# A change to a kernel

A Trainium2 kernel in raw Bass. Each change is traced through the code before it is run; then its result is given, and at the end why.

## The inputs

From the reference program:

~~~python
kernel_name = 'mk_seq_preln_d1_jaxref_r4_8b9ab8'
~~~

The reference program's inputs, by name, type and shape:

~~~text
L0_attn_x: float32 [2, 1024, 512]
L0_attn_Wq: float32 [512, 64]
L0_attn_Wk: float32 [512, 64]
L0_attn_Wv: float32 [512, 128]
L0_attn_Wo: float32 [128, 512]
L0_attn_Wb: float32 [512, 64]
L0_attn_bb: float32 [64]
L0_attn_Wd: float32 [512, 64]
L0_attn_bd: float32 [64]
L0_ffn_w1: float32 [1408, 512]
L0_ffn_w2: float32 [1408, 512]
L0_ffn_w3: float32 [512, 1408]
~~~

## The kernel

This version passes the check below. Parts that the changes do not touch are left out, as marked.

~~~python
import concourse.bass as bass
from concourse import mybir
from contextlib import ExitStack
class Steps:
    def __init__(self):
        self.n = 0
    def next(self):
        self.n += 1
        return self.n
def build_gated_delta_ternary_ffn(nc, x, Wq, Wk, Wv, Wo, Wb, bb, Wd, bd, w1, w2, w3, out):
    f32, f16, u32 = mybir.dt.float32, mybir.dt.float16, mybir.dt.uint32
    ALU, ACT, AX = mybir.AluOpType, mybir.ActivationFunctionType, mybir.AxisListType
    B, T, D = x.shape
    K, V, H = Wq.shape[1], Wv.shape[1], w1.shape[0]
    P = 128
    C = T // P
    DT, HT = D // P, H // P
    G = C // 2
    NL = 7
    FRONT = C - 2
    LN_EPS, Q_EPS = 1e-5, 1e-8
    WN = HT * D
    QU = 4
    SL = WN // QU
# ... lines 25 to 33 left out
    with ctx:
# ... lines 35 to 38 left out
        def sem(name):
            return ctx.enter_context(nc.semaphore(name))
        x_sb = sb("x_sb", [P, B, C, D])
        XT = DT * 512
        w_nat = sb("w_nat", [P, 3 * WN + XT])
        nat = [w_nat[:, at:at + WN] for at in (0, WN + XT, 2 * WN + XT)]
        w12T, w3T = sb("w12T", [P, 2 * DT, H], f16), sb("w3T", [P, HT, D], f16)
# ... lines 46 to 48 left out
        wo = sb("wo", [P, D])
        bias = sb("bias", [P, 2])
        store = sb("store", [P, C, 6 * P])
        X = sb("X", [P, NL, 2 * P])
        tot = sb("tot", [P, 2, P])
        tmk = sb("tmk", [P, 2, 2 * 2 * P])
        xn = sb("xn", [P, 2, B, D])
# ... lines 56 to 59 left out
        mv, mv2 = sb("mv", [P, C, B, 2]), sb("mv2", [P, C, B, 2])
        rs0, rs1 = sb("rs0", [P, 2 * C, B]), sb("rs1", [P, 2 * C, 2, B])
        rs, rs2 = sb("rs", [P, C, B]), sb("rs2", [P, C, B])
# ... lines 63 to 65 left out
        ones = sb("ones", [P, P])
        mask = sb("mask", [P, NL, P // 2])
        sc = sb("sc", [P, B, P])
        abs_part = sb("abs_part", [P, 3, QU])
        abs_sum = sb("abs_sum", [P, 3])
        thr = sb("thr", [P, 2, 3])
        under12 = sb("under12", [P, 2, D], f16)
        q12 = sb("q12", [P, QS, 2, D], f16)
        spare = xn[:, 0, :, :].rearrange("p b d -> p (b d)").bitcast(f16).rearrange("p (s d) -> p s d", d=D)
        q3, under3 = spare[:, 0:QS, :], spare[:, QS, :]
        GT = sb("GT", [P, P])
        S = sb("S", [P, V])
        oT = sb("oT", [P, B, P])
# ... lines 79 to 97 stand in the diff
        pab = [lev[:, b * 512:(b + 1) * 512] for b in range(B)]
        pco = [oc[:, b * 512:(b + 1) * 512] for b in range(B)]
        gt_at, upd_at = oc[:, 512 + P:512 + 2 * P], lev[:, 0:P]
        x_in = [sem(f"x_in{c}") for c in range(C)]
# ... lines 102 to 108 stand in the diff
        xn0_ready, xn1_ready = sem("xn0_ready"), sem("xn1_ready")
        tile_T = sem("tile_T")
        xnT0_ready, xnT1_ready = sem("xnT0_ready"), sem("xnT1_ready")
        proj_done, v_done, v_stored = sem("proj_done"), sem("v_done"), sem("v_stored")
# ... lines 113 to 120 stand in the diff
        factors_ready, chain_ready, levels_done = sem("factors_ready"), sem("chain_ready"), sem("levels_done")
        scores_ready, gt_ready, o_done = sem("scores_ready"), sem("gt_ready"), sem("o_done")
        state_ready, oT_ready, attn_done = sem("state_ready"), sem("oT_ready"), sem("attn_done")
        stats2_ready, rstd2_ready, xn2_ready = sem("stats2_ready"), sem("rstd2_ready"), sem("xn2_ready")
        xhi_ready, xlo0_ready, xlo1_ready, xT_in = (sem("xhi_ready"), sem("xlo0_ready"), sem("xlo1_ready"),
                                                    sem("xT_in"))
        gate_done, up_done = sem("gate_done"), sem("up_done")
        sig_ready, hid_ready, hi_ready, lo_ready = (sem("sig_ready"), sem("hid_ready"), sem("hi_ready"),
                                                    sem("lo_ready"))
        down_done, y_ready, y_stored = sem("down_done"), sem("y_ready"), sem("y_stored")
        def kept(c, a, b):
            return store[:, c, a * P:b * P]
# ... lines 133 to 147 left out
        for l in range(NL):
            off.append(off[-1] + P // 2 ** (l + 1))
        def tot_of(c, l):
            return tot[:, c % 2, off[l - 1]:off[l]]
        def factors(c, l):
            n = P // 2 ** (l + 1)
# ... lines 154 to 160 stand in the diff
            return bank[b] if c < FRONT else pd
        def z_bank(c):
            return bank[2] if c < FRONT else pd
        def wo_bank(c, b):
            return bank[b] if c < 2 else pab[b]
        UNITS = HT + DT
        PE_AFTER = {"levels": (2, 8), "o": (4, 10), "wo": (5, 11)}
        DVE_AFTER = {"chain0": (0, 6), "chain1": (1, 7), "masks": (2, 8), "state": (4, 10),
                     "norm2": (5, 11), "apply": (6, 12), "xlo": (7, 13)}
        ACT_AFTER = {"gt": (2, 8), "oT": (4, 10), "xhi": (7, 13)}
        POOL_AFTER = {"fetch": (0, 3), "norm2": (6, 12), "xlo": (7, 13)}
# ... lines 172 to 181 stand in the diff
            return x_sb[:, b, c, :]
        def xT_tile(c, b):
            at = 2 * (c % 2) + b
            return xT[:, c // 2, :, :, at * P:(at + 1) * P].rearrange("p s t n -> p (s t) n")
        def tiles(ap):
            return ap.rearrange("p (t n) -> p t n", t=DT)
# ... lines 188 to 193 left out
        def _(sp_):
            def load_x(c):
                for b in range(B):
                    sp_.dma_start(x_sb[:, b, c, :], x_v[:, b, c, :]).then_inc(x_in[c], 16)
            def load_w(n, h):
# ... lines 199 to 202 left out
                else:
                    at = slice(2 * h, 2 * h + 2)
                    sp_.dma_start(nat[2].rearrange("p (t r) -> p t r", t=DT)[:, at, :], w3_v[:, at, :]
                                  ).then_inc(w_in[n][h], 16)
            load_x(0)
            for dst, w in ((wqk[:, :, 0:K], Wq), (wqk[:, :, K:2 * K], Wk), (wbd[:, :, 0:K], Wb),
# ... lines 209 to 230 stand in the diff
                for b in range(B):
                    sp_.wait_ge((xlo0_ready, xlo1_ready)[b], c + 1)
                    sp_.dma_start_transpose(xT_tile(c, b), xs[:, b, :, :].rearrange("p s n -> p (s n)")
                                            ).then_inc(xT_in, 16)
            def turn_w12(j):
                sp_.wait_ge(quantised12, j + 1)
                sp_.dma_start_transpose(w12T[:, :, j * P:(j + 1) * P],
                                        q12[:, j % QS, :, :].rearrange("p a n -> p (a n)")
                                        ).then_inc(w12_in[j % QS], 16)
            def turn_w3(j):
                sp_.wait_ge(quantised3, j + 1)
                sp_.dma_start_transpose(w3T[:, j, :].rearrange("p (t n) -> p t n", t=DT), q3[:, j % QS, :]
                                        ).then_inc(w3_in[j % QS], 16)
            def store_y(g, m):
                sp_.wait_ge(y_ready, 4 * g + m + 1)
                sp_.dma_start(out_v[:, m % 2, 2 * g + m // 2, :],
# ... lines 247 to 256 stand in the diff
                        for j in W12_AT.get(u, ()):
                            turn_w12(j)
                        for j in W3_AT.get(u, ()):
# ... lines 260 to 264 left out
                    if u >= HT:
                        store_y(g, u - HT)
            sp_.wait_ge(y_stored, 16 * 4 * G)
        @block.gpsimd
        def _(pool):
            st = Steps()
# ... lines 271 to 287 stand in the diff
                    link(nc.gpsimd.affine_select(out=m, in_=level(ones[:, 0:P // 2], l),
                                                     compare_op=ALU.is_ge, fill=0.0, base=0,
                                                     pattern=[[-2 * h, n], [0, h]], channel_multiplier=1))
                    nc.gpsimd.affine_select(out=m, in_=m, compare_op=ALU.is_gt, fill=0.0, base=h,
                                            pattern=[[2 * h, n], [0, h]], channel_multiplier=-1)
            def rstd(c, n, mv, rs, scale, after=None):
# ... lines 294 to 297 left out
                link(nc.gpsimd.tensor_tensor(rs1[:, n, 1, :], rs1[:, n, 0, :], ve[:, n, :], ALU.mult))
                link(nc.gpsimd.tensor_scalar(rs1[:, n, 0, :], rs1[:, n, 1, :], -0.5 * scale, 1.5 * scale,
                                             ALU.mult, ALU.add))
                return nc.gpsimd.tensor_tensor(rs[:, c, :], rs1[:, n, 0, :], rs0[:, n, :], ALU.mult)
            def norm(c):
                pool.wait_ge(stats_ready, c + 1)
# ... lines 304 to 314 stand in the diff
                pool.wait_ge(u_ready, c + 1)
                nc.gpsimd.tensor_tensor(s.sp[:, 0, :], s.u_1, s.e_d, ALU.subtract)
                link(nc.gpsimd.tensor_tensor(s.sp[:, 1, :], s.z_pos, s.z_ln, ALU.add))
                link(nc.gpsimd.tensor_tensor(s.sp[:, 1, :], s.sp[:, 1, :], s.sp[:, 0, :], ALU.subtract))
                nc.gpsimd.tensor_tensor(kept(c, 2, 3), s.sp[:, 1, :], s.zkd[:, 0, :], ALU.mult)
                nc.gpsimd.tensor_copy(kept(c, 0, 1), s.zqb[:, 0, :])
                pool.wait_ge(beta_ready, c + 1)
                nc.gpsimd.tensor_tensor(kept(c, 1, 2), s.zqb[:, 0, :], kept(c, 3, 4),
                                        ALU.mult).then_inc(stored, 1)
            def fetch(c):
# ... lines 325 to 327 left out
                for l in range(NL):
# ... lines 329 to 334 left out
                    turn = nc.gpsimd.tensor_copy(m[:, 1, :, 0], t[:, :, 1])
                    if l < NL - 1:
                        pool.wait_ge(pool_steps, st.next())
                turn.then_inc(factors_ready, 1)
            def norm2(c):
                pool.wait_ge(stats2_ready, c + 1)
                rstd(c, C + c, mv2, rs2, XS).then_inc(rstd2_ready, 1)
            def attn(s, c):
                if s == "fetch":
                    fetch(c)
                if s == "norm2":
                    norm2(c)
                if s == "xlo":
                    xlo(c)
            def xlo(c):
# ... lines 350 to 352 left out
                nc.gpsimd.tensor_tensor(xs[:, 0, 1, :], xn2[:, 0, :], xs[:, 0, 0, :],
                                        ALU.subtract).then_inc(xlo0_ready, 1)
            def low(n):
# ... lines 356 to 388 stand in the diff
                for s, k in stages(POOL_AFTER, u):
                    attn(s, 2 + k)
            for g in range(1, G - 1):
                fetch(2 * g + 2)
# ... lines 393 to 399 stand in the diff
                norm2(2 * g + 3)
                if g == TAIL_G:
                    gates(FRONT)
                xlo(2 * g + 3)
                if g == TAIL_G:
                    gates(FRONT + 1)
        @block.scalar
        def _(act):
            st = Steps()
            def link(ins):
                ins.then_inc(act_steps, 1)
                act.wait_ge(act_steps, st.next())
            nc.scalar.preload_act_table_set("natural_log_exp_and_others")
            def evacuate_T(c):
                act.wait_ge(tile_T, 2 * c + 1)
                if c > 1:
# ... lines 416 to 421 stand in the diff
                    act.wait_ge(tile_T, 2 * c - 3)
                nc.scalar.activation(xn[:, c % 2, 0, :], tile(c, 0), ACT.Identity, scale=rs[:, c, 0:1],
# ... lines 424 to 431 stand in the diff
                    nc.scalar.activation(s.zqb[half(b), :, :], z[0:K, :, b, :], ACT.Copy)
                    copied = nc.scalar.activation(s.zkd[half(b), :, :], z[K:2 * K, :, b, :], ACT.Copy)
                copied.then_inc(z_copied, 1)
            def exps(c):
                s = scratch(c)
                act.wait_ge(z_copied, c + 1)
                nc.scalar.activation(s.z_abs, s.zkd[:, 1, :], ACT.Abs, bias=bias[:, 1:2])
                nc.scalar.activation(s.z_pos, s.zkd[:, 1, :], ACT.Relu, bias=bias[:, 1:2])
                link(nc.scalar.activation(s.e_b, s.zqb[:, 1, :], ACT.Exp, scale=-1.0, bias=bias[:, 0:1]))
                link(nc.scalar.activation(s.e_d, s.z_abs, ACT.Exp, scale=-1.0))
                nc.scalar.activation(s.z_ln, s.e_d, ACT.Ln, bias=ones[:, 0:1]).then_inc(z_ready, 1)
            def absum(i):
                n, q = i // QU, i % QU
# ... lines 445 to 451 stand in the diff
                    act.wait_ge(levels_done, c + 1)
                    nc.scalar.activation(GT[:, :], gt_at, ACT.Copy).then_inc(gt_ready, 1)
                if s == "oT":
                    act.wait_ge(o_done, c + 1)
                    if c > 0:
                        act.wait_ge(attn_done, c)
                    nc.scalar.activation(oT[:, :, :], oc[:, :].rearrange("p (b n) -> p b n", b=B)[:, :, 0:P],
                                         ACT.Copy).then_inc(oT_ready, 1)
                if s == "xhi":
                    if c > 0:
                        act.wait_ge(xT_in, 16 * B * c)
# ... lines 463 to 513 stand in the diff
                if s == "turned0":
                    evacuate_T(c)
                if s == "zcopy":
                    zcopy(c)
                if s == "exps":
                    exps(c)
            def group(g):
                for u in range(UNITS):
                    if u < HT:
                        act.wait_ge(gate_done, g * HT + u + 1)
                        if g * HT + u > 1:
                            act.wait_ge(hid_ready, g * HT + u - 1)
                        nc.scalar.activation(sig[:, u % 2, :], bank[2 * u % 3][:, :], ACT.Sigmoid,
                                             scale=1.0 / XS).then_inc(sig_ready, 1)
                    if 1 <= u <= HT:
                        act.wait_ge(hid_ready, g * HT + u)
                        if u == 1 and g > 0:
# ... lines 531 to 536 stand in the diff
                    if g == TAIL_G:
                        for s, k in stages(ACT_TAIL, u):
                            tail(s, FRONT + k)
# ... lines 540 to 542 left out
        def _(dve):
            st = Steps()
            def link(ins):
                ins.then_inc(dve_steps, 1)
                dve.wait_ge(dve_steps, st.next())
            def statistics(c, stats, mv, out_sem):
# ... lines 549 to 551 left out
                link(done)
                carry_wait()
                for b in range(B):
                    done = nc.vector.bn_aggr(mv[:, c, b, :], stats[:, c, b, :])
                done.then_inc(out_sem, 1)
# ... lines 557 to 562 stand in the diff
                    dve.wait_ge(v_done, c - 1)
                nc.vector.tensor_copy(turned(c)[:, :, 1, :], tiles(t_bank(c, 1)[:, :])).then_inc(xnT1_ready, 1)
            def vcopy(c):
                dve.wait_ge(v_done, c + 1)
                nc.vector.tensor_copy(kept(c, 4, 6), pd[:, 0:B * V]).then_inc(v_stored, 1)
            def gates(c):
                s = scratch(c)
                dve.wait_ge(z_ready, c + 1)
# ... lines 571 to 585 stand in the diff
                for n in range(2):
                    low = nc.vector.tensor_scalar(under12[:, n, :], nat[n][:, j * D:(j + 1) * D],
                                                  thr[:, 1, n:n + 1], None, ALU.is_lt)
                link(low)
                if j >= QS:
                    dve.wait_ge(w12_in[j % QS], 16 * (j // QS))
                for n in range(2):
                    high = nc.vector.scalar_tensor_tensor(q12[:, j % QS, n, :], nat[n][:, j * D:(j + 1) * D],
                                                          thr[:, 0, n:n + 1], under12[:, n, :],
                                                          ALU.is_gt, ALU.subtract)
                high.then_inc(quantised12, 1)
            def quantise3(j):
# ... lines 598 to 603 left out
                nc.vector.scalar_tensor_tensor(tiles(q3[:, j % QS, :]), piece, thr[:, 0, 2:3],
                                               tiles(under3), ALU.is_gt,
                                               ALU.subtract).then_inc(quantised3, 1)
# ... lines 607 to 617 left out
            def attn(s, c):
                if s == "chain0":
                    dve.wait_ge(factors_ready, c + 1)
                    dve.wait_ge(stored, c + 1)
# ... lines 622 to 648 left out
                if s == "norm2":
# ... lines 650 to 652 left out
                    done.then_inc(resid_ready, 1)
                    dve.wait_ge(resid_ready, c + 1)
                    statistics(c, stats2, mv2, stats2_ready)
                if s == "apply":
# ... lines 657 to 661 left out
                    for b in range(B):
                        nc.vector.tensor_scalar(xn2[:, b, :], tile(c, b), mv2[:, c, b, 0:1], rs2[:, c, b:b + 1],
                                                ALU.subtract, ALU.mult).then_inc(xn2_ready, 1)
                if s == "xlo":
                    if c > 0:
                        dve.wait_ge(xT_in, 16 * B * c)
                    dve.wait_ge(xhi_ready, B * c + 2)
                    nc.vector.tensor_tensor(xs[:, 1, 1, :], xn2[:, 1, :], xs[:, 1, 0, :],
                                            ALU.subtract).then_inc(xlo1_ready, 1)
# ... lines 671 to 726 stand in the diff
                        dve.wait_ge(up_done, g * HT + u + 1)
                        dve.wait_ge(sig_ready, g * HT + u + 1)
                        if g * HT + u > 1:
                            dve.wait_ge(hi_ready, g * HT + u - 1)
                            dve.wait_ge(lo_ready, g * HT + u - 1)
                        nc.vector.scalar_tensor_tensor(hid32[:, u % 2, :], bank[(2 * u + 1) % 3][:, :],
                                                       HS / XS, sig[:, u % 2, :], ALU.mult,
                                                       ALU.mult).then_inc(hid_ready, 1)
                    if 1 <= u <= HT and g > 0:
                        dve.wait_ge(hi_ready, g * HT + u)
                        nc.vector.tensor_tensor(hid[:, 1, u - 1, :], hid32[:, (u - 1) % 2, :],
                                                hid[:, 0, u - 1, :], ALU.subtract).then_inc(lo_ready, 1)
                    if u >= HT:
                        m = u - HT
                        dve.wait_ge(down_done, g * DT + m + 1)
                        y = tile(2 * g + m // 2, m % 2)
                        nc.vector.scalar_tensor_tensor(y, bank[(2 * HT + m) % 3][:, :], 1.0 / HS, y, ALU.mult,
                                                       ALU.add).then_inc(y_ready, 1)
# ... lines 745 to 750 stand in the diff
                        for s, k in stages(DVE_AFTER, u):
                            attn(s, 2 * g + 2 + k)
                    if g == TAIL_G:
                        for s, k in stages(DVE_TAIL, u):
                            tail(s, FRONT + k)
# ... lines 756 to 758 left out
        def _(pe):
            pe.wait_ge(consts, 1)
            def transposes(c, b):
                pe.wait_ge((xn0_ready, xn1_ready)[b], c + 1)
                if c < FRONT:
                    if c > 0:
                        pe.wait_ge((xnT0_ready, xnT1_ready)[b], c)
                elif b == 0:
                    pe.wait_ge(v_stored, c)
                else:
                    pe.wait_ge(xnT0_ready, c + 1)
                for t in range(DT):
                    done = nc.tensor.transpose(t_bank(c, b)[:, t * P:(t + 1) * P], xn[:, c % 2, b, t * P:(t + 1) * P],
                                               ident[:, :])
                done.then_inc(tile_T, 1)
            def project_z(c):
                pe.wait_ge(xnT0_ready, c + 1)
                pe.wait_ge(xnT1_ready, c + 1)
                if c > 0:
                    pe.wait_ge(z_copied, c)
                for a, w in enumerate((wqk, wbd)):
                    for t in range(DT):
                        done = nc.tensor.matmul(z_bank(c)[:, a * 256:(a + 1) * 256], w[:, t, :],
                                                turned(c)[:, t, :, :], start=t == 0, stop=t == DT - 1)
                done.then_inc(proj_done, 1)
            def project_v(c):
                if c > 0:
                    pe.wait_ge(v_stored, c)
                if c >= FRONT:
                    pe.wait_ge(z_copied, c + 1)
                for b in range(B):
                    for t in range(DT):
# ... lines 791 to 802 stand in the diff
                    if c > 0:
                        pe.wait_ge(state_ready, c)
                        pe.wait_ge(oT_ready, c)
                        if c > 2:
                            pe.wait_ge(resid_ready, c)
                    for l in range(NL):
# ... lines 809 to 814 left out
                    nc.tensor.transpose(gt_at, Gk(c, NL), ident[:, :]).then_inc(levels_done, 1)
                if s == "o":
# ... lines 817 to 826 left out
                    for b in range(B):
                        done = nc.tensor.matmul(upd_at[half(b), :], GT[:, half(b)], kept(c, 4 + b, 5 + b),
                                                start=True, stop=True)
                    done.then_inc(o_done, 1)
                if s == "wo":
                    pe.wait_ge(oT_ready, c + 1)
# ... lines 833 to 842 stand in the diff
            def tail(s, c):
                if s == "turn0":
                    transposes(c, 0)
                if s == "turn1":
                    transposes(c, 1)
                if s == "z":
# ... lines 849 to 882 stand in the diff
                    if n < 2 and g > 0:
                        pe.wait_ge(y_ready, g * DT - 1 + n)
                    return
                if m < 2 * HT:
                    pe.wait_ge(hid_ready if m % 2 else sig_ready, g * HT + m // 2 + 1)
                else:
                    pe.wait_ge(y_ready, g * DT + m - 2 * HT + 1)
            def group(g):
                if g == 0:
                    pe.wait_ge(resid_ready, 2)
                    pe.wait_ge(z_copied, FRONT)
                pe.wait_ge(xT_in, 64 * g + 64)
                for u in range(UNITS):
# ... lines 896 to 908 left out
                    else:
                        m = u - HT
                        bank_free(g, 2 * HT + m)
                        for part in range(2):
                            for j in range(HT):
                                if m == 0:
                                    pe.wait_ge((hi_ready, lo_ready)[part], g * HT + j + 1)
                                    if g == 0 and part == 0:
                                        pe.wait_ge(w3_in[j % QS], 16 * (j // QS + 1))
                                done = nc.tensor.matmul(bank[(2 * HT + m) % 3][:, :],
                                                        hid[:, part, j, m * P:(m + 1) * P], w3T[:, j, :],
                                                        start=part == 0 and j == 0,
                                                        stop=part == 1 and j == HT - 1)
                        done.then_inc(down_done, 1)
# ... lines 923 to 928 stand in the diff
            for g in range(G):
                group(g)
_INS = ['L0_attn_x', 'L0_attn_Wq', 'L0_attn_Wk', 'L0_attn_Wv', 'L0_attn_Wo', 'L0_attn_Wb', 'L0_attn_bb',
# ... lines 932 to 950 left out
~~~

## The check

Each version is built for the chip and then run in the instruction-level simulator with its race detector on. The run must end, and the outputs must be finite and agree with the reference within bounds. A version can fail by a data race, a semaphore race, a deadlock, NaN or inf, wrong values, a read of memory that it has not written, or a refusal by the build. The simulator fills memory that was never written with NaN and refuses most reads of bytes that still belong to an earlier tile.

## Change 1, to the kernel above

~~~diff
--- before.py
+++ after.py
@@ -79,19 +79,25 @@
         hid = w_nat[:, 0:WN].bitcast(f16).rearrange("p (j s n) -> p s j n", s=2, j=HT)
         xT = w_nat[:, WN:WN + G * XT].bitcast(f16).rearrange("p (g s t n) -> p g s t n", g=G, s=2, t=DT)
         gap = w_nat[:, WN:WN + XT]
-        abs_out = gap[:, 0:SL].bitcast(f16).rearrange("p (s n) -> p s n", s=2)
+        abs_out = [w12T[:, DT * k:DT * k + DT, 2 * P:2 * P + SL // DT] for k in range(2)]
+        abs3_out = [w3T[:, HT - 6 + 3 * k:HT - 3 + 3 * k, :].rearrange("p a n -> p (a n)")[:, 0:SL].rearrange(
+            "p (t n) -> p t n", t=DT) for k in range(2)]
         xnT_tail = gap.rearrange("p (a t b n) -> p a t b n", a=2, t=DT, b=B)
         late = xnT[:, :, :, :, :].rearrange("p a t b n -> p (a t b n)")
         sig = late[:, 0:2 * 512].rearrange("p (s n) -> p s n", s=2)
         hid32 = late[:, 2 * 512:4 * 512].rearrange("p (s n) -> p s n", s=2)
         X_odd = w12T[:, :, H - 4 * P:H].bitcast(f32)
         class Scratch:
-            def __init__(self, flat):
+            def __init__(self, flat, z_ln=None, u_1=None):
                 self.zqb, self.zkd, self.sp = (
                     flat[:, 2 * n * P:2 * (n + 1) * P].rearrange("p (a n) -> p a n", a=2) for n in range(3))
-                self.e_b, self.e_d, self.z_abs, self.z_pos, self.z_ln, self.u_1 = (
-                    flat[:, n * P:(n + 1) * P] for n in range(6, 12))
-        scratch_front = Scratch(w3T[:, HT - 6:HT, :].rearrange("p a n -> p (a n)").bitcast(f32))
+                self.e_b, self.e_d, self.z_abs, self.z_pos = (flat[:, n * P:(n + 1) * P] for n in range(6, 10))
+                self.z_ln = flat[:, 10 * P:11 * P] if z_ln is None else z_ln
+                self.u_1 = flat[:, 11 * P:12 * P] if u_1 is None else u_1
+        w3T_flat = w3T[:, :, :].rearrange("p a n -> p (a n)").bitcast(f32)
+        aside = w12T[:, :, H - 6 * P:H - 4 * P].bitcast(f32)
+        scratch_front = [Scratch(w3T_flat[:, (HT - 6) * D // 2:HT * D // 2]),
+                         Scratch(w3T_flat[:, 0:10 * P], aside[:, 0, :], aside[:, 1, :])]
         scratch_tail = [Scratch(nat[2][:, (2 + 3 * k) * D:(5 + 3 * k) * D]) for k in range(2)]
         bank = [pb(f"ffn{n}") for n in range(3)]
         lev, oc, pd = pb("lev", n=1024), pb("oc", n=1024), pb("pd")
@@ -102,7 +108,7 @@
         w_in = [[sem(f"w{n + 1}_load{h}") for h in range(2)] for n in range(3)]
         weights_in, wv_in, wo_in = sem("weights_in"), sem("wv_in"), sem("wo_in")
         bias_in = sem("bias_in")
-        consts = sem("consts")
+        consts, filled = sem("consts"), sem("filled")
         resid_ready = sem("resid_ready")
         pool_steps, dve_steps, act_steps = sem("pool_steps"), sem("dve_steps"), sem("act_steps")
         stats_ready, rstd_ready = sem("stats_ready"), sem("rstd_ready")
@@ -113,8 +119,8 @@
         z_copied, z_ready, beta_ready, u_ready = (sem("z_copied"), sem("z_ready"), sem("beta_ready"),
                                                   sem("u_ready"))
         stored = sem("stored")
-        abs_done, abs_summed, sums_spread, thr_ready = (sem("abs_done"), sem("abs_summed"), sem("sums_spread"),
-                                                        sem("thr_ready"))
+        abs_done, abs_summed, sums_spread = sem("abs_done"), sem("abs_summed"), sem("sums_spread")
+        ABS12, ABS3 = slice(0, 2), slice(2, 3)
         quantised12, quantised3 = sem("quantised12"), sem("quantised3")
         w12_in = [sem(f"w12_in{n}") for n in range(QS)]
         w3_in = [sem(f"w3_in{n}") for n in range(QS)]
@@ -154,7 +160,7 @@
             at = 2 * (2 * P - P // 2 ** l * 2)
             return tmk[:, c % 2, at:at + 4 * n]
         def scratch(c):
-            return scratch_front if c < FRONT else scratch_tail[c - FRONT]
+            return scratch_front[c % 2] if c < FRONT else scratch_tail[c - FRONT]
         def turned(c):
             return (xnT if c < FRONT else xnT_tail)[:, c % 2, :, :, :]
         def t_bank(c, b):
@@ -172,10 +178,10 @@
         TAIL_G = 1
         PE_TAIL = {"turn0": (5, 9), "turn1": (6, 10), "z": (7, 11), "v": (8, 12)}
         ACT_TAIL = {"norm0": (4, 5), "turned0": (6, 10), "zcopy": (8, 12), "exps": (11, 12)}
-        DVE_TAIL = {"mean_var": (2, 3), "turned1": (7, 11), "gates": (12, 13),
+        DVE_TAIL = {"mean_var": (2, 3), "norm1": (4, 5), "turned1": (7, 11), "gates": (12, 13),
                     "vcopy": (8, 12)}
-        W12_AT = {u: (u + 4,) for u in range(HT - 4)}
-        W3_AT = {3: (0,), 4: (1,), 5: (2,), 6: (3,), 7: (4, 5), 8: (6, 7), 9: (8, 9), 10: (10,)}
+        W12_AT = {u: (u + 2,) for u in range(HT - 2)}
+        W3_AT = {4: (0,), 5: (1,), 6: (2,), 7: (3, 4), 8: (5, 6), 9: (7, 8), 10: (9, 10)}
         def stages(after, u):
             return [(s, k) for s in after for k in range(2) if after[s][k] == u]
         def tile(c, b):
@@ -209,22 +215,22 @@
                            (wbd[:, :, K:2 * K], Wd)):
                 sp_.dma_start(dst, w.rearrange("(t p) k -> p t k", p=P)).then_inc(weights_in, 16)
             load_x(1)
+            load_x(2)
             sp_.dma_start(wv[:, :, :], Wv.rearrange("(t p) k -> p t k", p=P)).then_inc(wv_in, 16)
             for b in range(B):
                 rows = slice(b * K, (b + 1) * K)
                 sp_.dma_start(bias[rows, 0:1], bb.rearrange("(k o) -> k o", o=1)).then_inc(bias_in, 16)
                 sp_.dma_start(bias[rows, 1:2], bd.rearrange("(k o) -> k o", o=1)).then_inc(bias_in, 16)
             load_w(0, 0)
-            load_x(2)
+            load_x(3)
             load_w(0, 1)
+            load_x(4)
             load_w(1, 0)
-            load_x(3)
+            load_x(5)
             load_w(1, 1)
-            load_x(4)
+            sp_.dma_start(wo[:, :], Wo).then_inc(wo_in, 16)
             load_w(2, 0)
-            load_x(5)
             load_w(2, 1)
-            sp_.dma_start(wo[:, :], Wo).then_inc(wo_in, 16)
             load_x(6)
             load_x(7)
             def turn_x(c):
@@ -247,10 +253,8 @@
                               x_sb[:, m % 2, 2 * g + m // 2, :]).then_inc(y_stored, 16)
             turn_x(0)
             turn_w12(0)
+            turn_x(1)
             turn_w12(1)
-            turn_x(1)
-            turn_w12(2)
-            turn_w12(3)
             for g in range(G):
                 for u in range(UNITS):
                     if g == 0:
@@ -271,17 +275,14 @@
             def link(ins):
                 ins.then_inc(pool_steps, 1)
                 pool.wait_ge(pool_steps, st.next())
-            nc.gpsimd.memset(ones[:, :], 1.0)
             nc.gpsimd.memset(rconst[:, 0, :], LN_EPS)
             nc.gpsimd.memset(rconst[:, 1, :], -0.5)
-            nc.gpsimd.memset(tmk[:, :, :], 1.0)
-            nc.gpsimd.memset(sc[:, :, :], 0.0)
-            nc.gpsimd.memset(S[:, :], 0.0)
             link(nc.gpsimd.memset(ident[:, :], 0.0))
             nc.gpsimd.affine_select(out=ident[:, :], in_=ident[:, :], compare_op=ALU.not_equal,
                                     fill=1.0, base=0, pattern=[[-1, P]], channel_multiplier=1
                                     ).then_inc(consts, 1)
             def make_masks(levels):
+                pool.wait_ge(filled, 1)
                 for l in levels:
                     h, n = 2 ** l, P // 2 ** (l + 1)
                     m = level(mask[:, l, :], l)
@@ -304,11 +305,6 @@
                 link(rstd(c, c, mv, rs, 1.0))
                 nc.gpsimd.tensor_scalar(shift[:, c:c + 1], mv[:, c, 0, 0:1], rs[:, c, 0:1], -1.0,
                                         ALU.mult, ALU.mult).then_inc(rstd_ready, 1)
-            def apply(c):
-                if c > 1:
-                    pool.wait_ge(tile_T, 2 * c - 2)
-                nc.gpsimd.tensor_scalar(xn[:, c % 2, 1, :], tile(c, 1), mv[:, c, 1, 0:1], rs[:, c, 1:2],
-                                        ALU.subtract, ALU.mult).then_inc(xn1_ready, 1)
             def gates(c):
                 s = scratch(c)
                 pool.wait_ge(z_ready, c + 1)
@@ -356,33 +352,27 @@
                 pool.wait_ge(hi_ready, n)
                 nc.gpsimd.tensor_tensor(hid[:, 1, n - 1, :], hid32[:, (n - 1) % 2, :], hid[:, 0, n - 1, :],
                                         ALU.subtract).then_inc(lo_ready, 1)
-            make_masks(range(5, NL))
+            make_masks(range(4, NL))
             norm(0)
-            apply(0)
-            make_masks(range(3, 5))
             norm(1)
-            apply(1)
-            make_masks(range(3))
             norm(2)
-            apply(2)
+            make_masks(range(2, 4))
+            norm(3)
             gates(0)
-            norm(3)
-            apply(3)
+            make_masks(range(2))
             fetch(0)
+            norm(4)
             gates(1)
-            norm(4)
-            apply(4)
             fetch(1)
+            norm(5)
             gates(2)
-            norm(5)
-            apply(5)
             gates(3)
+            norm2(0)
             gates(4)
-            norm2(0)
             xlo(0)
-            gates(5)
             norm2(1)
             xlo(1)
+            gates(5)
             for u in range(UNITS):
                 if 1 <= u <= HT:
                     low(u)
@@ -393,7 +383,6 @@
                 if g == TAIL_G:
                     for k in range(2):
                         norm(FRONT + k)
-                        apply(FRONT + k)
                 fetch(2 * g + 3)
                 norm2(2 * g + 2)
                 xlo(2 * g + 2)
@@ -416,6 +405,13 @@
                     act.wait_ge(v_done, c - 1)
                 nc.scalar.activation(turned(c)[:, :, 0, :], tiles(t_bank(c, 0)[:, :]), ACT.Copy
                                      ).then_inc(xnT0_ready, 1)
+                if c < FRONT:
+                    act.wait_ge(tile_T, 2 * c + 2)
+                    nc.scalar.activation(turned(c)[:, :, 1, :], tiles(t_bank(c, 1)[:, :]), ACT.Copy
+                                         ).then_inc(xnT1_ready, 1)
+            def vcopy(c):
+                act.wait_ge(v_done, c + 1)
+                nc.scalar.activation(kept(c, 4, 6), pd[:, 0:B * V], ACT.Copy).then_inc(v_stored, 1)
             def apply(c):
                 act.wait_ge(rstd_ready, c + 1)
                 if c > 1:
@@ -424,8 +420,8 @@
                                      bias=shift[:, c:c + 1]).then_inc(xn0_ready, 1)
             def zcopy(c):
                 s = scratch(c)
-                if 0 < c < FRONT:
-                    act.wait_ge(stored, c)
+                if 1 < c < FRONT:
+                    act.wait_ge(stored, c - 1)
                 act.wait_ge(proj_done, c + 1)
                 z = z_bank(c)[:, :].rearrange("p (a b n) -> p a b n", a=2, b=B)
                 for b in range(B):
@@ -445,7 +441,9 @@
                 act.wait_ge(w_in[n][q // 2], 16)
                 if i > 1:
                     act.wait_ge(abs_done, i - 1)
-                nc.scalar.activation(abs_out[:, i % 2, :], nat[n][:, q * SL:(q + 1) * SL], ACT.Abs,
+                if n == 2:
+                    act.wait_ge(stored, FRONT - 1)
+                nc.scalar.activation((abs3_out if n == 2 else abs_out)[i % 2], tiles(nat[n][:, q * SL:(q + 1) * SL]), ACT.Abs,
                                      accum_out=abs_part[:, n, q:q + 1]).then_inc(abs_done, 1)
             def attn(s, c):
                 if s == "gt":
@@ -463,51 +461,55 @@
                     for b in range(B):
                         act.wait_ge(xn2_ready, B * c + b + 1)
                         nc.scalar.activation(xs[:, b, 0, :], xn2[:, b, :], ACT.Copy).then_inc(xhi_ready, 1)
-            act.wait_ge(consts, 1)
+            act.wait_ge(filled, 1)
             apply(0)
             act.wait_ge(bias_in, 64)
             link(nc.scalar.activation(bias[:, 0:1], bias[:, 0:1], ACT.Copy, scale=-1.0))
             evacuate_T(0)
             apply(1)
+            zcopy(0)
             evacuate_T(1)
+            apply(2)
+            exps(0)
+            vcopy(0)
             absum(0)
-            apply(2)
-            zcopy(0)
+            zcopy(1)
             evacuate_T(2)
-            exps(0)
+            apply(3)
+            exps(1)
+            vcopy(1)
             absum(1)
+            zcopy(2)
+            evacuate_T(3)
+            exps(2)
+            apply(4)
+            vcopy(2)
             absum(2)
-            apply(3)
-            zcopy(1)
-            evacuate_T(3)
-            exps(1)
+            attn("gt", 0)
             absum(3)
+            zcopy(3)
+            evacuate_T(4)
+            attn("oT", 0)
+            exps(3)
+            apply(5)
+            vcopy(3)
             absum(4)
+            attn("gt", 1)
             absum(5)
-            apply(4)
-            zcopy(2)
-            evacuate_T(4)
-            exps(2)
-            attn("gt", 0)
+            zcopy(4)
+            evacuate_T(5)
+            exps(4)
+            attn("oT", 1)
+            vcopy(4)
             absum(6)
             absum(7)
-            apply(5)
-            zcopy(3)
-            evacuate_T(5)
-            attn("oT", 0)
-            exps(3)
-            absum(8)
-            absum(9)
-            attn("gt", 1)
-            zcopy(4)
-            attn("oT", 1)
-            exps(4)
-            absum(10)
-            absum(11)
             attn("xhi", 0)
             zcopy(5)
             exps(5)
+            vcopy(5)
             attn("xhi", 1)
+            absum(8)
+            absum(9)
             def tail(s, c):
                 if s == "norm0":
                     apply(c)
@@ -531,6 +533,8 @@
                             act.wait_ge(down_done, g * DT)
                         nc.scalar.activation(hid[:, 0, u - 1, :], hid32[:, (u - 1) % 2, :],
                                              ACT.Copy).then_inc(hi_ready, 1)
+                    if g == 0 and u < QU - 2:
+                        absum(2 * QU + 2 + u)
                     if g < G - 1:
                         for s, k in stages(ACT_AFTER, u):
                             attn(s, 2 * g + 2 + k)
@@ -557,6 +561,12 @@
             def mean_var(c):
                 dve.wait_ge(x_in[c], 32)
                 statistics(c, stats, mv, stats_ready)
+            def apply(c):
+                dve.wait_ge(rstd_ready, c + 1)
+                if c > 1:
+                    dve.wait_ge(tile_T, 2 * c - 2)
+                nc.vector.tensor_scalar(xn[:, c % 2, 1, :], tile(c, 1), mv[:, c, 1, 0:1], rs[:, c, 1:2],
+                                        ALU.subtract, ALU.mult).then_inc(xn1_ready, 1)
             def evacuate_T(c):
                 dve.wait_ge(tile_T, 2 * c + 2)
                 if c > 1:
@@ -571,15 +581,15 @@
                 nc.vector.tensor_scalar(s.u_1, s.e_d, 1.0, -1.0, ALU.add, ALU.add).then_inc(u_ready, 1)
                 link(nc.vector.tensor_scalar(s.e_b, s.e_b, 1.0, None, ALU.add))
                 nc.vector.reciprocal(kept(c, 3, 4), s.e_b).then_inc(beta_ready, 1)
-            def sum_up():
-                dve.wait_ge(abs_done, 3 * QU)
-                nc.vector.tensor_reduce(abs_sum[:, :], abs_part[:, :, :], AX.X, ALU.add).then_inc(abs_summed, 1)
-            def thresholds():
-                dve.wait_ge(sums_spread, 1)
-                link(nc.vector.tensor_scalar(thr[:, 0, :], pd[:, 0:3], 0.5 / (H * D), 0.5 * Q_EPS,
+            def sum_up(which):
+                dve.wait_ge(abs_done, which.stop * QU)
+                nc.vector.tensor_reduce(abs_sum[:, which], abs_part[:, which, :], AX.X,
+                                        ALU.add).then_inc(abs_summed, 1)
+            def thresholds(which):
+                dve.wait_ge(sums_spread, which.stop - 1)
+                link(nc.vector.tensor_scalar(thr[:, 0, which], pd[:, which], 0.5 / (H * D), 0.5 * Q_EPS,
                                              ALU.mult, ALU.add))
-                nc.vector.tensor_scalar(thr[:, 1, :], thr[:, 0, :], -1.0, None, ALU.mult).then_inc(thr_ready, 1)
-                dve.wait_ge(thr_ready, 1)
+                link(nc.vector.tensor_scalar(thr[:, 1, which], thr[:, 0, which], -1.0, None, ALU.mult))
             def quantise12(j):
                 if j > 0:
                     dve.wait_ge(quantised12, j)
@@ -671,56 +681,54 @@
             def tail(s, c):
                 if s == "mean_var":
                     mean_var(c)
+                if s == "norm1":
+                    apply(c)
                 if s == "turned1":
                     evacuate_T(c)
                 if s == "vcopy":
                     vcopy(c)
                 if s == "gates":
                     gates(c)
+            nc.vector.memset(S[:, :], 0.0)
+            nc.vector.memset(sc[:, :, :], 0.0)
+            nc.vector.memset(tmk[:, :, :], 1.0)
+            nc.vector.memset(ones[:, :], 1.0).then_inc(filled, 1)
             mean_var(0)
             mean_var(1)
-            evacuate_T(0)
-            evacuate_T(1)
+            apply(0)
             mean_var(2)
-            vcopy(0)
-            evacuate_T(2)
+            apply(1)
+            apply(2)
+            mean_var(3)
             gates(0)
-            mean_var(3)
-            vcopy(1)
-            evacuate_T(3)
+            apply(3)
+            mean_var(4)
             gates(1)
-            mean_var(4)
             attn("chain0", 0)
             attn("chain1", 0)
-            vcopy(2)
-            evacuate_T(4)
-            gates(2)
+            apply(4)
             mean_var(5)
             attn("masks", 0)
+            gates(2)
             attn("chain0", 1)
             attn("chain1", 1)
-            vcopy(3)
-            evacuate_T(5)
             attn("state", 0)
+            apply(5)
             gates(3)
+            attn("masks", 1)
             attn("norm2", 0)
-            attn("masks", 1)
-            vcopy(4)
             attn("state", 1)
             gates(4)
-            sum_up()
             attn("apply", 0)
-            thresholds()
+            attn("norm2", 1)
+            sum_up(ABS12)
             attn("xlo", 0)
-            attn("norm2", 1)
+            thresholds(ABS12)
+            attn("apply", 1)
             quantise12(0)
-            vcopy(5)
+            attn("xlo", 1)
+            quantise12(1)
             gates(5)
-            attn("apply", 1)
-            quantise12(1)
-            attn("xlo", 1)
-            quantise12(2)
-            quantise12(3)
             def group(g):
                 for u in range(UNITS):
                     if u < HT:
@@ -745,6 +753,10 @@
                     if g == 0:
                         for j in W12_AT.get(u, ()):
                             quantise12(j)
+                        if u == 2:
+                            sum_up(ABS3)
+                        if u == 3:
+                            thresholds(ABS3)
                         for j in W3_AT.get(u, ()):
                             quantise3(j)
                     if g < G - 1:
@@ -791,12 +803,11 @@
                         done = nc.tensor.matmul(pd[:, b * V:(b + 1) * V], turned(c)[:, t, b, :], wv[:, t, :],
                                                 start=t == 0, stop=t == DT - 1)
                 done.then_inc(v_done, 1)
-            def spread():
-                pe.wait_ge(abs_summed, 1)
-                pe.wait_ge(v_stored, FRONT - 1)
-                nc.tensor.matmul(pd[:, 0:3], ones[:, :], abs_sum[:, :], start=True, stop=True
+            def spread(which):
+                pe.wait_ge(abs_summed, which.stop - 1)
+                pe.wait_ge(v_stored, FRONT)
+                nc.tensor.matmul(pd[:, which], ones[:, :], abs_sum[:, which], start=True, stop=True
                                  ).then_inc(sums_spread, 1)
-                pe.wait_ge(thr_ready, 1)
             def attn(s, c):
                 if s == "levels":
                     pe.wait_ge(chain_ready, c + 1)
@@ -833,10 +844,8 @@
                     if c >= 2:
                         pe.wait_ge(state_ready, c + 1)
                     else:
-                        pe.wait_ge(xnT0_ready, FRONT)
-                        pe.wait_ge(xnT1_ready, FRONT)
-                        if c > 0:
-                            pe.wait_ge(resid_ready, c)
+                        pe.wait_ge(xnT0_ready, FRONT - 1 + c)
+                        pe.wait_ge(xnT1_ready, FRONT - 1 + c)
                     for b in range(B):
                         done = nc.tensor.matmul(wo_bank(c, b)[:, :], oT[:, b, :], wo[:, :], start=True, stop=True)
                     done.then_inc(attn_done, 1)
@@ -849,34 +858,38 @@
                     project_z(c)
                 if s == "v":
                     project_v(c)
-            for b in range(B):
-                transposes(0, b)
+            def turn(c):
+                for b in range(B):
+                    transposes(c, b)
+            turn(0)
             pe.wait_ge(weights_in, 16 * 4)
-            for b in range(B):
-                transposes(1, b)
             project_z(0)
+            turn(1)
             pe.wait_ge(wv_in, 16)
             project_v(0)
-            for c in range(1, FRONT):
-                if c + 1 < FRONT:
-                    for b in range(B):
-                        transposes(c + 1, b)
-                if c == 3:
-                    attn("levels", 0)
-                if c == 4:
-                    attn("levels", 1)
-                    pe.wait_ge(wo_in, 16)
-                    attn("wo", 0)
-                if c == 5:
-                    attn("wo", 1)
-                project_z(c)
-                if c == 3:
-                    attn("o", 0)
-                if c == 4:
-                    attn("o", 1)
-                if c == FRONT - 1:
-                    spread()
-                project_v(c)
+            project_z(1)
+            turn(2)
+            project_v(1)
+            project_z(2)
+            turn(3)
+            project_v(2)
+            attn("levels", 0)
+            project_z(3)
+            turn(4)
+            attn("o", 0)
+            project_v(3)
+            attn("levels", 1)
+            pe.wait_ge(wo_in, 16)
+            attn("wo", 0)
+            project_z(4)
+            pe.wait_ge(resid_ready, 1)
+            turn(5)
+            attn("o", 1)
+            project_v(4)
+            attn("wo", 1)
+            project_z(5)
+            project_v(5)
+            spread(ABS12)
             def bank_free(g, n):
                 m = n - 3
                 if m < 0:
@@ -923,6 +936,8 @@
                     if g < G - 1:
                         for s, k in stages(PE_AFTER, u):
                             attn(s, 2 * g + 2 + k)
+                    if g == 0 and u == 3:
+                        spread(ABS3)
                     if g == TAIL_G:
                         for s, k in stages(PE_TAIL, u):
                             tail(s, FRONT + k)
~~~

### Trace

1. Hunks in order.
- Buffers: `abs_out` leaves `gap` for `w12T`; new `abs3_out` in `w3T`; `scratch_front` becomes a pair, the odd one split over `w3T` and `aside` in `w12T`.
- Semaphores: `filled` added, `thr_ready` removed; `ABS12` and `ABS3` slices.
- Schedules: `DVE_TAIL` gains `norm1`; `W12_AT`, `W3_AT` shift.
- SP: loads and first turns reordered.
- Pool: `ones`, `tmk`, `sc`, `S` memsets and `apply` removed; masks regrouped.
- ACT: both front halves of `evacuate_T`, `vcopy`, looser `zcopy` wait, new order, `absum(10)` and `absum(11)` in group 0.
- DVE: `apply`, split `sum_up`/`thresholds`, four memsets, new order.
- PE: split `spread` on `pd`, changed "wo" waits, unrolled front.

2. Sizes. The input shapes and the code give P=128, D=512, DT=4, HT=11, H=1408, C=8, G=4, FRONT=6, WN=5632, SL=1408. `spare` holds four rows of 512 f16, so QS=3. `abs_out` is columns 256..607 of `w12T`, `aside` 640..895, `X_odd` 896..1407: disjoint. `w3T_flat[:, 0:10 * P]` is tiles 0..4; the even scratch and `abs3_out` share tiles 5..10. `aside[:, 0, :]` is 128 f32, contiguous. SL // DT = 352, so input and output of `absum` are both [128, 4, 352].

3. Does a weight turn overwrite a live dump? `turn_w12(0)` and `(1)` write columns 0..255. `turn_w12(2)` writes 256..383 after `quantised12` 3, which follows `dve.wait_ge(abs_done, which.stop * QU)` with value 8. `absum(8..11)` write `w3T` only. Closed by that wait.

4. Does `abs3_out` overwrite the even scratch? Last even chunk is 4. `act.wait_ge(stored, FRONT - 1)` is 5, meaning Pool `gates(4)` finished, which itself waited `beta_ready` 5. Closed. `turn_w3(5)` follows `quantise3(5)`, behind `sum_up(ABS3)` at 12. Closed.

5. Is the odd scratch dead when turned over? `turn_w12(5)` covers `aside[:, :, 0:64]` columns. DVE quantises 5 in unit 3 after `lo_ready` 2; `low(1)` comes after Pool `gates(5)` on Pool's queue. `turn_w3(0)` in unit 4 is later still. `zcopy(c)` waits `stored` c-1, that is `gates(c-2)`: with two scratches, the exact previous user. Chunk 5 waits 4, chunk 3 waits 2. Closed.

6. Does later quantising collide with `hid` or `xT`? `hid[:, :, j, :]` is row j of `nat[0]`. ACT writes row u-1 in unit u after `hid_ready` u, issued in DVE unit u-1; `quantise12(u-1)` ran in unit u-3. The last, j=10, is quantised in unit 8 and overwritten in unit 11. `xT` group 1 is `nat[1]` rows 0..3, quantised by unit 1, while `xlo(2)` comes in unit 7. PE's weight j=u is quantised in unit u-2. The turn placement inside the omitted SP lines is unseen, but DVE's `xlo1_ready` gates it.

7. Who fills the moved constants? DVE memsets `S`, `sc`, `tmk`, `ones`, increment on the last; the Trainium skill gives VectorE a strict FIFO queue. Pool waits `filled` in `make_masks` before any `ones` read or `fetch`; ACT waits it before the `ones` bias. PE needs only `ident` first; its later reads of `S` and `ones` follow `chain_ready` and `abs_summed` from DVE. All masks precede `fetch(0)`; the final `affine_select` has no link, but `factors_ready` is raised by later Pool work behind links. The fetch body is partly left out.

8. `xn` and `xnT`. DVE `apply(c)` waits `rstd_ready` c+1 and `tile_T` 2c-2, both transposes of c-2: chunk 2 needs 2, chunk 5 needs 8, chunk 7 needs 12. In the tail `apply(6)` writes half 1 of `xn[:, 0]`, where `q3` lived; DVE is in g=1 unit 4, behind group-0 down products that waited `w3_in`. The half-1 front copy on ACT waits `tile_T` 2c+2 after `v_done` c-1, so `turned(c)` is free.

9. Two engines now raise `xnT1_ready` and `v_stored`. ACT supplies counts 1..6 of each. DVE's seventh comes after `tile_T` 14 and `v_done` 7, and PE had passed 6 (`transposes(5)`, `project_z(5)`, `spread`) before. No wait can be met by either. Closed.

10. PSUM. "wo" 0 uses `bank[0]` and `bank[1]`: `xnT0_ready`, `xnT1_ready` at 5 mean chunk 4 evacuated. `pe.wait_ge(resid_ready, 1)` then precedes `turn(5)`. "wo" 1 waits 6. Group 0 waits `resid_ready` 2 and `z_copied` 6. The removed wait for c=1 is thus kept before `turn(5)`. `pd`: first `spread` waits `v_stored` 6; the second waits `abs_summed` 2, which DVE raises after the first `thresholds` has read `pd`. The skill's bank × quadrant collision rule is met by that order. `start=True` clears bits, not data, and columns 0:2 are already read.

11. Is there a cycle? Front, PE order: Z0, T1, V0, Z1, T2, V1, Z2, T3, V2, L0, Z3, T4, O0, V3, L1, W0, Z4, T5, O1, V4, W1, Z5, V5.
- First trip: ACT `evacuate_T(1)` needs T1, which needs `apply(1)` on both engines, both earlier. `vcopy(0)` needs V0, after T1.
- Middle: ACT `attn("gt", 0)` needs L0, so DVE `chain0` 0, so `fetch(0)` and `gates(0)`; `exps(0)` and `exps(1)` are already issued. `evacuate_T(4)` needs T4, whose DVE `apply(4)` follows chain 0 only. `oT` 0 needs O0, from "masks" 0 and "gt" 0. `gt` 1 needs L1: `chain1` 1 follows `gates(2)`, whose `exps(2)` ran; `state` 0 follows O0.
- Late: `evacuate_T(5)` needs T5, needing `resid_ready` 1: DVE passes `apply(5)`, `gates(3)` (`exps(3)` done), "masks" 1, then "norm2" 0 on W0. Closed.

12. End of front. `thresholds(ABS12)` needs `spread`, hence `vcopy(5)`, hence ACT's `xhi` 0 (DVE "apply" 0, earlier) and `zcopy(5)` (`stored` 4, Z5). W1 needs `oT` 1, before `xhi` 0. `xhi` 1 needs "apply" 1, behind thresholds, after `vcopy(5)`. Pool `norm2(1)` follows `xlo(0)`, which "apply" 0 and `xhi` 0 feed. DVE `gates(5)` precedes group 0 and needs only `exps(5)`. SP takes `turn_x(0)`, `turn_w12(0)`, `turn_x(1)`, `turn_w12(1)`, matching DVE's order.

13. Group 0. `absum(11)` in ACT unit 1; DVE `sum_up(ABS3)` in unit 2 sees 12; PE `spread(ABS3)` ends unit 3; DVE `thresholds(ABS3)` in unit 3 follows its `up_done` 4 wait, which PE meets before spreading. Slots: `quantise12(10)` waits turn 7 (unit 5); `quantise3(6)` waits turn 3 (unit 7). `W3_AT` lists 0..10 once. In g=1, `norm(6)` follows `mean_var` in unit 2 and serves DVE `norm1` in unit 4; `fetch(5)` still precedes chain 5 in unit 6.

14. Readers of `kept(c, 4, 6)`: O0 follows V2, which waited `v_stored` 2; O1 follows V3, which waited 3. DVE readers in omitted lines cannot be checked; nothing printed has one.

15. No fault follows. The riskiest new access is the odd scratch laid over `aside` and `w3T` tiles 0..4, closed by DVE's `lo_ready` wait before the turns and by `stored` c-1. Residual risk lies in the omitted lines. The forecast is a pass.

Verdict before the run: it passes the check (chance of passing: 80 in 100).

### Result

The version passed the check. It also gave the right result on a Trainium2 chip.

## Why change 1 passed

A near version failed with a data race:

~~~text
RaceCondition: Single-core race (core 0)
WRITE(w_nat) without proper synchronization with prior op WRITE(w_nat) which is Activation instruction #83, but this WRITE is only synchronized with Activation instructions through #81. The current op is SDMA packets on HWDGE queue of SP (qSPDynamicHW) engines 0,1,2,3,4,5,6,7,8,9,10,11,12,13,14,15 (#32 on engine 0).
Prior Instruction I-960 : ACT Activation wait:S[abs_done]>=6 out=[dt.float16@w_nat_set+12672:[[37888, 128], [1, 1408]], dt.float32@abs_part_set+7:[[12, 128], [1, 1]]] in=[dt.float32@w_nat_set+11904:[[18944, 128], [1, 1408]], 0, 1, 0] func=ActivationFunctionType.Abs  update:S[abs_done]++1
[cut]
~~~

From that version to this one (the hunks that bear on the fault; 5 others are left out):

~~~diff
--- before.py
+++ after.py
@@ -80,7 +80,7 @@
         xT = w_nat[:, WN:WN + G * XT].bitcast(f16).rearrange("p (g s t n) -> p g s t n", g=G, s=2, t=DT)
         gap = w_nat[:, WN:WN + XT]
-        abs_out = [gap[:, 0:SL].bitcast(f16).rearrange("p (s n) -> p s n", s=2)[:, k, :] for k in range(2)]
-        abs3_out = [w3T[:, HT - 6 + 3 * k:HT - 3 + 3 * k, :].rearrange("p a n -> p (a n)")[:, 0:SL]
-                    for k in range(2)]
+        abs_out = [w12T[:, DT * k:DT * k + DT, 2 * P:2 * P + SL // DT] for k in range(2)]
+        abs3_out = [w3T[:, HT - 6 + 3 * k:HT - 3 + 3 * k, :].rearrange("p a n -> p (a n)")[:, 0:SL].rearrange(
+            "p (t n) -> p t n", t=DT) for k in range(2)]
         xnT_tail = gap.rearrange("p (a t b n) -> p a t b n", a=2, t=DT, b=B)
         late = xnT[:, :, :, :, :].rearrange("p a t b n -> p (a t b n)")
@@ -504,6 +503,6 @@
             vcopy(4)
             absum(6)
+            absum(7)
             attn("xhi", 0)
-            absum(7)
             zcopy(5)
             exps(5)
~~~

The riskiest point is where the `ACT.Abs` dump lands. In the near version `abs_out` lay in `gap`, the bytes that `xT` uses for group 0, and ACT ran `attn("xhi", 0)` before `absum(7)`.

The message's earlier write waits `abs_done>=6` and fills `abs_part` element 7, so it is `absum(7)`. Its output starts at f16 element 12672, which is 2*(5632+704): slot 1 of `gap`. The later write is an SP transfer, likely `turn_x(0)` for b=0. That transfer waits only for Pool's `xlo0_ready`. The wait chain reaches ACT no further than `xhi` (likely #81), while the dump is #83. For b=1, `xlo1_ready` comes after `sum_up(ABS12)`, which waits for all eight sums.

This version removes the overlap: `abs_out = [w12T[:, DT * k:DT * k + DT, 2 * P:2 * P + SL // DT] ...`. It also issues `absum(7)` before `xhi` 0. Either change alone likely suffices (not run).

The new place holds because turns 0 and 1 write columns 0..255, while turn 2 follows `quantised12` 3, behind `dve.wait_ge(abs_done, which.stop * QU)`.

The kernel before the change also dumped into `gap`, but every `absum` preceded `attn("xhi", 0)`.

The deciding rule comes from the message: a DMA's write must be synchronized with an engine's prior write to the same bytes.

The trace in hindsight. The forecast was right. Steps 2 and 3 decided it for the dump: columns 256..607 of `w12T`, closed by the wait for eight sums. The trace never asked what leaving `gap` prevents, the `turn_x` overlap, and named the odd scratch as riskiest.

False details:
- Step 3, "`absum(8..11)` write `w3T` only": they also write `abs_part`.
- Step 6, "DVE's `xlo1_ready` gates it": it gates only the b=1 transfer of each chunk; b=0 waits for Pool's `xlo0_ready`, likely the half that raced in the near version.
- Step 9, "passed 6 (`transposes(5)`": that call waits for 5; `project_z(5)` and `spread` wait for 6.
- Step 11, "`apply(4)` follows chain 0 only": `gates(0)`, `gates(1)` and `mean_var(4)` also precede it; none closes a cycle.

Steps 6, 7 and 14 admit left-out lines; step 13's `quantise3(6)` slot wait also rests on them. The run met no fault there in the simulator; the chip result was right too.

To carry over. When a scratch dump shares bytes with a later DMA target, check that each DMA's own wait chain reaches past the last dump on the dumping engine, for each half separately, because one half may be gated by a different engine.
